# A change to a kernel

A Trainium2 kernel in raw Bass. Each change is traced through the code before it is run; then its result is given, and at the end why.

## The inputs

The reference program's inputs, by name, type and shape:

~~~text
x: float32 [32, 64, 128]
ctx_1024: float32 [32, 1601, 128]
L0_xattn_qkv_w: float32 [384, 128]
L0_xattn_qkv_b: float32 [384]
L0_xattn_sa_out_w: float32 [128, 128]
L0_xattn_sa_out_b: float32 [128]
L0_xattn_in_proj_w: float32 [384, 128]
L0_xattn_in_proj_b: float32 [384]
L0_xattn_mha_out_w: float32 [128, 128]
L0_xattn_mha_out_b: float32 [128]
L0_xattn_lin1_w: float32 [512, 128]
L0_xattn_lin1_b: float32 [512]
L0_xattn_lin2_w: float32 [128, 512]
L0_xattn_lin2_b: float32 [128]
L0_xattn_ln1_g: float32 [128]
L0_xattn_ln1_b: float32 [128]
L0_xattn_ln2_g: float32 [128]
L0_xattn_ln2_b: float32 [128]
L0_xattn_ln3_g: float32 [128]
L0_xattn_ln3_b: float32 [128]
L0_attn_wq: float32 [128, 128]
L0_attn_w_down: float32 [128, 64]
L0_attn_wk_up: float32 [64, 128]
L0_attn_wv_up: float32 [64, 128]
L0_attn_wo: float32 [128, 128]
L0_ffn_gate_weight: float32 [32, 128]
L0_ffn_e_score_correction_bias: float32 [32]
L0_ffn_experts_gate_up: float32 [32, 128, 128]
L0_ffn_experts_down: float32 [32, 128, 64]
L0_ffn_shared_gate_w: float32 [128, 128]
L0_ffn_shared_up_w: float32 [128, 128]
L0_ffn_shared_down_w: float32 [128, 128]
L1_xattn_W_Q: float32 [128, 128]
L1_xattn_b_Q: float32 [128]
L1_xattn_W_K: float32 [128, 128]
L1_xattn_b_K: float32 [128]
L1_xattn_W_V: float32 [128, 128]
L1_xattn_b_V: float32 [128]
L1_xattn_W_O: float32 [128, 128]
L1_xattn_b_O: float32 [128]
L1_attn_Wq: float32 [128, 128]
L1_attn_bq: float32 [128]
L1_attn_Wk: float32 [128, 128]
L1_attn_bk: float32 [128]
L1_attn_Wv: float32 [128, 128]
L1_attn_bv: float32 [128]
L1_attn_Wo: float32 [128, 128]
L1_attn_bo: float32 [128]
L1_attn_Ws1: float32 [128, 64]
L1_attn_bs1: float32 [64]
L1_attn_Ws2: float32 [64, 1]
L1_attn_bs2: float32 [1]
L1_ffn_W_in: float32 [2040, 128]
L1_ffn_b_in: float32 [2040]
L1_ffn_W_out: float32 [128, 2040]
~~~

## The kernel

This version passes the check below. Parts that the changes do not touch are left out, as marked.

~~~python
from contextlib import ExitStack
import numpy as np
import concourse.bass as bass
from concourse import mybir
ALU = mybir.AluOpType
ACT = mybir.ActivationFunctionType
AX = mybir.AxisListType
F32 = mybir.dt.float32
BF16 = mybir.dt.bfloat16
B, S, D, NK = 32, 64, 128, 1601
N = B * S
CH = 512
NC = N // CH
EPS = 1e-5
MASKED = -1e30
E, EI, TOPK, NG, TOPG = 32, 64, 6, 8, 4
GS = E // NG
ROUTE_SCALE = 2.5
TREES, NODES, INNER, LEAVES = 8, 255, 127, 128
FF = 512
SEL_K = 16
RAW = 96
ROWS = 98
TILE = 128
KTILES = [(t * TILE, min(TILE, NK - t * TILE)) for t in range(-(-NK // TILE))]
BIG = 3e38
class Attention:
    def __init__(self, name, heads, cross, masked=False, values_k=D):
        self.name, self.H, self.cross, self.masked, self.values_k = name, heads, cross, masked, values_k
# ... lines 30 to 54 left out
        self.keys = NK if cross else S
# ... lines 56 to 59 left out
        self.NE = len(self.exps)
        self.units = heads // 2
        q4 = -(-NK // 4)
        self.kchunks = [(c * q4, min(q4, NK - c * q4)) for c in range(4)] if cross else []
        self.vjobs = [list(range(i, min(i + 3, len(self.tiles)))) for i in range(0, len(self.tiles), 3)]
        if cross:
            self.mjobs = [[(u, c0, n)] for u in range(self.units) for c0, n in self.kchunks]
        else:
            self.mjobs = [[(u, 0, S) for u in range(self.units)]]
        self.rjobs = self.W // 512
        self.jobs = ([("K", j) for j in range(len(self.kchunks))] + [("V", j) for j in range(len(self.vjobs))]
                     + [("M", j) for j in range(len(self.mjobs))] + [("R", j) for j in range(self.rjobs)])
        self.krows = ROWS + 1 if masked else ROWS
        self.scale = 1.0 / float(np.sqrt(self.d))
    def steps(self):
        K, V, M, R = ([j for j in self.jobs if j[0] == k] for k in "KVMR")
        if not self.cross:
            prep = V + M + [("Z", 0)] + R
            return [("S", 0), ("E", 0)], prep, [("P", 0), ("O", 0)]
        n = self.NE
        early = 1 + (n > 8)
        parts = [[] for _ in range(n)]
        parts[0] = K
        late = V[2:]
        parts[1] = V[:1] if early == 2 else V[:2]
        if early == 2:
            parts[2] = V[1:2]
        first, last = early + 1, n - 2
        for i, m in enumerate(M):
            parts[first + i * (last - first + 1) // len(M)].append(m)
        parts[n - 1] = [("Z", 0)] + late
        return parts, R
    def merged(self, main, prep):
        if not self.cross:
            a, p, z = self.steps()
            return (a if main else []) + (p if prep else []) + (z if main else [])
        parts, R = self.steps()
        out = [("S", 0)] if main else []
        for e in range(self.NE):
            if main:
                out.append(("E", e))
                if e + 1 < self.NE:
                    out.append(("S", e + 1))
            if prep:
                out += parts[e]
            if main:
                out.append(("P", e))
        if main:
            out.append(("O", 0))
        if prep:
            out += R
        return out
    def order(self):
        return [s for s in self.merged(False, True) if s[0] in "KVMR"]
WORK = 3
def bank_plan(att):
    order = att.order()
    count = [0] * WORK
    plan = {}
    for u in range(2):
        for j, job in enumerate(order):
            bank = (u * len(order) + j) % WORK
            plan[(u, job)] = (bank, count[bank], j)
            count[bank] += 1
    return plan, count, len(order)
XA0 = Attention("xa0", 8, True)
SA0 = Attention("sa0", 16, False, masked=True, values_k=64)
XA1 = Attention("xa1", 16, True)
SA1 = Attention("sa1", 16, False, masked=True)
W_PARTS = [("mean", D), ("ones", D), ("c_q", D), ("c_k", D), ("c_v", D), ("c_o", D), ("c_wq", D), ("bias", 64),
           ("m_sel", 8),
           ("xa0_k", D), ("xa0_v", XA0.NV), ("xa0_vb", XA0.NV), ("xa0_o", 2 * D), ("xa0_den", 2 * D),
           ("lin1", FF), ("lin2", FF), ("rope", 2 * S), ("sa0_q", 2 * D), ("down", 64), ("sa0_k", 2 * D),
           ("sa0_v", SA0.NV), ("sa0_vb", SA0.NV), ("sa0_o", 2 * D), ("den16", 2 * D),
# ... lines 134 to 141 left out
W_COLS = _o
B_PARTS = [("ident16", D), ("tree", INNER + LEAVES + 1), ("hm2", 2), ("hm4", 4), ("krow", 4 * S), ("qrow", 16 * S)]
# ... lines 144 to 147 left out
B_COLS = _o
BIASES = ["c_bq", "c_bk", "c_bv", "c_bo", "g1", "b1", "bq0", "bk0", "bo0", "g2", "b2", "l1b0", "l1b1", "l1b2", "l1b3",
          "l2b", "g3", "b3", "bq1", "bk1", "bo1", "s_bq", "s_bk", "s_bo", "bs1", "bs2", "thr0", "thr1"]
BIAS_AT = {n: i for i, n in enumerate(BIASES)}
assert len(BIASES) <= 64
def kernel_body(nc, xT, ctxT, wpack, bpack, experts, picks, trees, outT, stop=99):
    ctx = ExitStack()
    with ctx:
        def sb(name, shape, dt):
            return ctx.enter_context(nc.sbuf_tensor(name, shape, dt))
        sems = {}
        def sem(name):
            if name not in sems:
                sems[name] = ctx.enter_context(nc.semaphore(name))
            return sems[name]
        ps = ctx.enter_context(nc.psum_tensor("ps", [128, 8, 512], F32))
        W = sb("W", [128, W_COLS], F32)
        WB = sb("WB", [128, B_COLS], BF16)
        X = sb("X", [128, N], F32)
        T = sb("T", [128, N], F32)
        ABO = sb("ABO", [128, 10240], F32)
        A = ABO[:, 0:N]
        Bt = ABO[:, N:2 * N]
        C = sb("C", [128, N], F32)
        QS = sb("QS", [128, 4, N], BF16)
        HL = sb("HL", [128, 2, N], BF16)
        CT = sb("CT", [128, 2, NK], F32)
        KST = sb("KST", [128, 2, 4, NK], BF16)
        KSA = KST[:, :, :, :].rearrange("p a g k -> p (a g k)")[:, 0:4 * N].rearrange("p (g n) -> p g n", g=4)
        KSS = sb("KSS", [128, 2, 4, S], BF16)
        V = sb("V", [128, 2, len(KTILES), 144], F32)
        QW = sb("QW", [128, 2, 16 * S], BF16)
        QSL = sb("QSL", [128, 2, 4, S], BF16)
        Pb = sb("Pb", [128, 2, 1024], F32)
        OE = sb("OE", [128, 2, 320], F32)
        MX = sb("MX", [128, 2, 32], F32)
        MG = sb("MG", [128, 2, 8], F32)
        MH = sb("MH", [128, 2, 8, 2], BF16)
        epst = sb("epst", [128, 1], F32)
        DEC = sb("DEC", [128, 2, CH], BF16)
        NSB = sb("NSB", [B, 2, S], BF16)
        def w(name, a=0, b=None, rows=128):
            o, n = W_AT[name]
            return W[0:rows, o + a:o + (n if b is None else b)]
        def wb(name, rows=128):
            o, n = B_AT[name]
            return WB[0:rows, o:o + n]
        def bias(name, rows=128):
            o = W_AT["bias"][0] + BIAS_AT[name]
            return W[0:rows, o:o + 1]
        def ck(t, c):
            return t[:, c * CH:(c + 1) * CH]
        def hi_bank(c):
            return ps[:, 4 + c, :]
        def lo_bank(c):
            return ps[:, c, :]
        def layernorm(role, eng, call, src, dst, ready, gain=None, shift=None):
# ... lines 205 to 207 left out
            SQ, SD = C, C
# ... lines 209 to 239 left out
        def split_rows(role, eng, call, done, stacked, kind):
            stacked_s = sem("stacked")
            if role == "sp":
                eng.wait_ge(done[0], done[1] + NC - 1)
                order = (0, 0, 1) if kind == "q" else (0, 1, 0)
                for g in range(4):
                    for p, part in enumerate(order):
                        eng.dma_start(stacked[32 * p:32 * p + 32, g, :],
                                      HL[32 * g:32 * g + 32, part, :]).then_inc(stacked_s, 16)
            return stacked_s, (call + 1) * 12 * 16
# ... lines 250 to 257 left out
                    eng.wait_ge(pe_s, n + c + 1)
                    nc.scalar.activation(ck(HL[:, 0, :], c), lo_bank(c), ACT.Identity,
                                         bias=bias(bname)).then_inc(hi_s, 1)
                if role == "dve":
                    eng.wait_ge(hi_s, n + c + 1)
                    nc.vector.scalar_tensor_tensor(ck(HL[:, 1, :], c), lo_bank(c), bias(bname), ck(HL[:, 0, :], c),
                                                   ALU.add, ALU.subtract).then_inc(lo_s, 1)
            return lo_s, n + 1
        def attention(role, eng, att, q_ready, src):
            plan, per_pair, n_jobs = bank_plan(att)
            t = att.name
            kind = t if att.cross else "self"
            W_, hg = att.W, att.hg
            Oall = (ABO[:, 6144:6144 + B * att.NO] if att.H == 8 else ABO[:, 0:B * att.NO]).rearrange(
                "p (b o) -> p b o", b=B)
            kst = KST if att.cross else KSS
            s_ctx = [sem(f"{kind}_ctx{i}") for i in range(2)]
            s_q = [sem(f"{kind}_q{i}") for i in range(2)]
            s_kst = [sem(f"{kind}_kst{i}") for i in range(2)]
# ... lines 277 to 296 left out
            def base(s):
                return counted.get(s.name, 0)
            def settled(eng, role):
                eng.sem_inc(sem(f"{role}_settled"), 1)
            def half(b):
                if isinstance(b, int):
                    return b % 2, b // 2
                i, k = b
                return k % 2, i + k // 2
            def val(b):
                return b if isinstance(b, int) else b[0] * 2 + b[1]
            def bank_of(b, job):
                return plan[(half(b)[0], job)][0]
            def filled_at(b, job):
                return val(b) * n_jobs + plan[(half(b)[0], job)][2] + 1
            def freed_at(b, job):
                u, pair = half(b)
                bank, before, _ = plan[(u, job)]
                return pair * per_pair[bank] + before + 1
            def is_first(b, n=1):
                return isinstance(b, int) and b < n
            def pe_step(main, prep, step):
                k, j = step
                if k == "S":
                    b = main
                    u, _ = half(b)
                    slot = (u * att.NE + j) % 2
                    if j == 0:
                        for r in range(att.rjobs):
                            eng.wait_ge(free[bank_of(b, ("R", r))], base(free[bank_of(b, ("R", r))]) + freed_at(b, ("R", r)))
                    if not (is_first(b) and j < 2):
                        eng.wait_ge(exps, base(exps) + val(b) * att.NE + j - 1)
                    for ti, tile in enumerate(att.exps[j]):
                        k0, n = att.tiles[tile]
# ... lines 331 to 337 left out
                if k == "P":
# ... lines 339 to 341 left out
                    if j == 0:
                        last_v = ("V", len(att.vjobs) - 1)
                        for v in range(max(0, last_v[1] - WORK + 1), last_v[1] + 1):
                            eng.wait_ge(free[bank_of(b, ("V", v))], base(free[bank_of(b, ("V", v))]) + freed_at(b, ("V", v)))
                        if not is_first(b):
                            eng.wait_ge(oev, base(oev) + val(b))
                        else:
                            eng.wait_ge(ready, base(ready) + 1)
                    eng.wait_ge(exps, base(exps) + val(b) * att.NE + j + 1)
                    if not att.cross:
                        settled(eng, role)
# ... lines 353 to 356 left out
                            mm = nc.tensor.matmul(
                                ps[32 * quad:32 * quad + m, 4, oc:oc + nh * S], V[0:n, u, tile, v0:v0 + m],
                                Pb[0:n, slot, ti * W_ + h0 * S:ti * W_ + (h0 + nh) * S],
                                start=(tile == 0 and r == 0), stop=(tile == len(att.tiles) - 1),
                                skip_group_check=True, tile_position=(0, 32 * quad))
                    mm.then_inc(pv, 1)
                if k in ("K", "V", "M", "R"):
                    b = prep
                    u, pair = half(b)
                    bank, before, _ = plan[(u, step)]
                    if not (isinstance(b, int) and b // 2 == 0 and before == 0):
                        eng.wait_ge(free[bank], base(free[bank]) + pair * per_pair[bank] + before)
                    pb = ps[:, 5 + bank, :]
                if k == "K":
                    if j == 0:
                        eng.wait_ge(s_ctx[u], base(s_ctx[u]) + pair * 16 + 16)
                    c0, n = att.kchunks[j]
                    nc.tensor.matmul(pb[:, 0:n], w(f"{t}_k"), CT[:, u, c0:c0 + n],
                                     start=True, stop=True).then_inc(filled, 1)
                if k == "V":
                    if j == 0 and not att.cross:
                        eng.wait_ge(s_ctx[u], base(s_ctx[u]) + pair * 16 + 16)
                    if not att.cross:
                        settled(eng, role)
# ... lines 381 to 386 left out
                if k == "M":
                    if j == 0:
                        eng.wait_ge(qbuilt, base(qbuilt) + val(b) + 1)
                        eng.wait_ge(s_kst[u], base(s_kst[u]) + (pair + 1) * 16 * kst_dmas)
                        if att.masked:
                            eng.wait_ge(s_q[u], base(s_q[u]) + (pair + 1) * 16 * q_dmas)
                    rows = att.krows if att.masked else RAW
                    for i, (unit, c0, n) in enumerate(att.mjobs[j]):
# ... lines 395 to 397 left out
                if k == "R":
                    if j == 0:
                        eng.wait_ge(negm, base(negm) + val(b) + 1)
                    for i in range(4):
                        mm = nc.tensor.matmul(ps[96:98, 5 + bank, i * 128:(i + 1) * 128], MH[:, u, j * 4 + i, :],
                                              wb("ident16"), start=True, stop=True, tile_position=(0, 96))
                    mm.then_inc(filled, 1)
            def act_step(main, prep, step):
                k, j = step
                if k == "E":
# ... lines 408 to 412 left out
                    if not (is_first(b, 2) and (b if isinstance(b, int) else 9) * att.NE + j < 2):
                        eng.wait_ge(pv, base(pv) + val(b) * att.NE + j - 1)
                    eng.wait_ge(scores, base(scores) + val(b) * att.NE + j + 1)
                    src_ps = ps[0:n, 2 * slot:2 * slot + 2, :].rearrange("p a c -> p (a c)")[:, 0:cols]
                    nc.scalar.activation(Pb[0:n, slot, 0:cols], src_ps, ACT.Exp, scale=att.scale).then_inc(exps, 1)
                if k == "O":
                    b = main
                    u, pair = half(b)
                    eng.wait_ge(pv, base(pv) + (val(b) + 1) * att.NE)
                    if not is_first(b, 2):
                        eng.wait_ge(s_oout[u], base(s_oout[u]) + pair * 16)
                    nc.scalar.activation(OE[:, u, 0:att.NO], ps[:, 4, 0:att.NO], ACT.Copy).then_inc(oev, 1)
                if k == "K":
# ... lines 426 to 429 left out
                    c0, n = att.kchunks[j]
                    eng.wait_ge(filled, base(filled) + filled_at(b, step))
                    nc.scalar.activation(HL[:, 0, c0:c0 + n], ps[:, 5 + bank_of(b, step), 0:n], ACT.Identity,
                                         bias=bias(f"bk{t[-1]}")).then_inc(khi, 1)
                if k == "R":
                    b = prep
                    u, _ = half(b)
                    eng.wait_ge(filled, base(filled) + filled_at(b, step))
                    nc.scalar.activation(QW[96:98, u, j * 512:(j + 1) * 512], ps[96:98, 5 + bank_of(b, step), :],
                                         ACT.Copy).then_inc(free[bank_of(b, step)], 1)
            def dve_step(main, prep, step):
                k, j = step
                b = prep
# ... lines 443 to 446 left out
                if k == "K":
                    c0, n = att.kchunks[j]
                    eng.wait_ge(khi, base(khi) + val(b) * len(att.kchunks) + j + 1)
                    nc.vector.scalar_tensor_tensor(HL[:, 1, c0:c0 + n], pb[:, 0:n], bias(f"bk{t[-1]}"),
                                                   HL[:, 0, c0:c0 + n], ALU.add, ALU.subtract).then_inc(free[bank], 1)
                if k == "V":
                    eng.wait_ge(filled, base(filled) + filled_at(b, step))
                    if j == 0 and not is_first(b, 2):
                        eng.wait_ge(pv, base(pv) + (val(b) - 1) * att.NE)
                    ts = att.vjobs[j]
                    n = att.tiles[ts[0]][1]
                    nc.vector.tensor_tensor(
                        V[0:n, u, ts[0]:ts[0] + len(ts), 0:att.NV],
                        pb[0:n, 0:len(ts) * att.NV].rearrange("p (t v) -> p t v", t=len(ts)),
                        w(f"{t}_vb")[0:n, :].unsqueeze(1).broadcast_to([n, len(ts), att.NV]),
                        ALU.add).then_inc(free[bank], 1)
                if k == "M":
                    eng.wait_ge(filled, base(filled) + filled_at(b, step))
                    m = len(att.mjobs[j])
                    if j == 0 and not is_first(b, 2):
                        eng.wait_ge(negm, base(negm) + val(b) - 1)
                    src_ps = pb[:, 0:att.mjobs[j][0][2]] if m == 1 else pb[:, 0:m * S].rearrange("p (a c) -> p a c", a=m)
                    nc.vector.reduce_max(MX[:, u, j * m:(j + 1) * m], src_ps, AX.X).then_inc(free[bank], 1)
                if k == "Z":
                    u, pair = half(b)
                    for m in range(max(0, len(att.mjobs) - WORK), len(att.mjobs)):
                        eng.wait_ge(free[bank_of(b, ("M", m))], base(free[bank_of(b, ("M", m))]) + freed_at(b, ("M", m)))
                    top = MX[:, u, 0:att.units]
                    if att.cross:
                        top = MG[:, u, 0:att.units]
                        nc.vector.reduce_max(top, MX[:, u, 0:att.units * 4].rearrange("p (a c) -> p a c", c=4),
                                             AX.X).then_inc(mx, 1)
                        eng.wait_ge(mx, base(mx) + val(b) * 2 + 1)
                    if not is_first(b, 2):
                        for r in range(att.rjobs):
                            bb = b - 2 if isinstance(b, int) else (b[0] - 1, b[1])
                            eng.wait_ge(free[bank_of(b, ("R", r))], base(free[bank_of(b, ("R", r))]) + freed_at(bb, ("R", r)))
                    nc.vector.tensor_scalar(MH[:, u, 0:att.units, 0], top, -1.0, None, ALU.mult).then_inc(mx, 1)
                    eng.wait_ge(mx, base(mx) + ((val(b) + 1) * (2 if att.cross else 1)))
                    nc.vector.scalar_tensor_tensor(MH[:, u, 0:att.units, 1], top, -1.0, MH[:, u, 0:att.units, 0],
                                                   ALU.mult, ALU.subtract).then_inc(negm, 1)
            def pool_item(b):
                u, pair = half(b)
                eng.wait_ge(s_q[u], base(s_q[u]) + (pair + 1) * 16 * q_dmas)
                if not is_first(b, 2):
                    eng.wait_ge(scores, base(scores) + (val(b) - 1) * att.NE)
                settled(eng, role)
                if att.masked:
                    nc.gpsimd.memset(QW[96:98, u, :], 0.0).then_inc(sem(f"{kind}_qz"), 1)
                hm = wb("hm2" if hg == 2 else "hm4", rows=RAW)
                out = QW[0:RAW, u, 0:W_].rearrange("p (g h q) -> p g h q", g=4, h=hg)
                q4 = QSL[0:RAW, u, :, :].unsqueeze(2).broadcast_to([RAW, 4, hg, S])
                m4 = hm.unsqueeze(1).unsqueeze(3).broadcast_to([RAW, 4, hg, S])
                if att.masked:
                    eng.wait_ge(sem(f"{kind}_qz"), base(sem(f"{kind}_qz")) + val(b) + 1)
                nc.gpsimd.tensor_tensor(out, q4, m4, ALU.mult).then_inc(qbuilt, 1)
            def sp_load(b):
                u, pair = half(b)
                if not is_first(b, 2):
                    bb = b - 2 if isinstance(b, int) else (b[0] - 1, b[1])
                    last_v = ("V", len(att.vjobs) - 1)
                    eng.wait_ge(filled, base(filled) + filled_at(bb, last_v))
                    settled(eng, role)
                if att.cross:
                    eng.dma_start(CT[:, u, :], ctxT[val(b)]).then_inc(s_ctx[u], 16)
                else:
                    kk = att.values_k
                    eng.dma_start(CT[0:kk, u, 0:S], src[0:kk, bass.ds(val(b) * S, S)]).then_inc(s_ctx[u], 16)
                if not is_first(b, 2):
                    eng.wait_ge(qbuilt, base(qbuilt) + val(b) - 1)
                    settled(eng, role)
                eng.dma_start(QSL[0:RAW, u, :, :], QS[0:RAW, :, bass.ds(val(b) * S, S)]).then_inc(s_q[u], 16)
                if not att.cross:
                    if not is_first(b, 2):
                        eng.wait_ge(scores, base(scores) + (val(b) - 1) * att.NE)
                        settled(eng, role)
                    eng.dma_start(KSS[0:RAW, u, :, :], KSA[0:RAW, :, bass.ds(val(b) * S, S)]).then_inc(s_kst[u], 16)
                    if mask_dmas:
                        eng.dma_start(KSS[98:99, u, :, :],
                                      nsel[0:1, 0, bass.ds(val(b) * S, S)].unsqueeze(1).broadcast_to([1, 4, S])
                                      ).then_inc(s_kst[u], 16)
                        eng.dma_start(QW[98:99, u, :].rearrange("p (h q) -> p h q", h=16),
                                      nsel[0:1, 1, bass.ds(val(b) * S, S)].unsqueeze(1).broadcast_to([1, 16, S])
                                      ).then_inc(s_q[u], 16)
            def sp_stack(b):
                u, pair = half(b)
                if not is_first(b, 2):
                    eng.wait_ge(scores, base(scores) + (val(b) - 1) * att.NE)
                    settled(eng, role)
                for j in range(max(0, 4 - WORK), 4):
                    eng.wait_ge(free[bank_of(b, ("K", j))], base(free[bank_of(b, ("K", j))]) + freed_at(b, ("K", j)))
                    settled(eng, role)
                for p, part in enumerate((0, 1, 0)):
                    for g in range(4):
                        ins = eng.dma_start(KST[32 * p:32 * p + 32, u, g, :], HL[32 * g:32 * g + 32, part, 0:NK])
                        ins.then_inc(s_kst[u], 16)
            def sp_out(b):
                u, pair = half(b)
                eng.wait_ge(oev, base(oev) + val(b) + 1)
                settled(eng, role)
                eng.dma_start(Oall[:, val(b), :] if isinstance(b, int) else Oall[:, bass.ds(val(b), 1), :],
                              OE[:, u, 0:att.NO] if isinstance(b, int) else OE[:, u, 0:att.NO].unsqueeze(1)
                              ).then_inc(s_oout[u], 16)
# ... lines 550 to 563 left out
                    o, n = B_AT["krow"]
                    eng.dma_start(KSS[98:99, u, :, :].rearrange("p g k -> p (g k)"), WB[0:1, o:o + n]).then_inc(sem("sa0_mask"), 16)
                    o, n = B_AT["qrow"]
                    eng.dma_start(QW[98:99, u, :], WB[0:1, o:o + n]).then_inc(sem("sa0_mask"), 16)
            if role == "pe" and att is SA0:
                eng.wait_ge(sem("sa0_mask"), 64)
            step_of = {"pe": pe_step, "act": act_step, "dve": dve_step}
            if role in step_of:
                f = step_of[role]
                def item(main, prep):
                    for step in att.merged(main is not None, prep is not None):
                        f(main, prep, step)
                item(None, 0)
                item(0, 1)
                item(1, 2)
                with eng.Fori(1, B // 2 - 1) as i:
                    item((i, 0), (i, 1))
                    item((i, 1), (i, 2))
                item(B - 2, B - 1)
                item(B - 1, None)
            if role == "pool":
                pool_item(0)
                pool_item(1)
                with eng.Fori(1, B // 2) as i:
                    pool_item((i, 0))
                    pool_item((i, 1))
            if role == "sp":
                def sp_item(main, prep, load):
                    if load is not None:
                        sp_load(load)
                    if prep is not None and att.cross:
                        sp_stack(prep)
                    if main is not None:
                        sp_out(main)
                sp_load(0)
                sp_item(None, 0, 1)
                sp_item(0, 1, 2)
                sp_item(1, 2, 3)
                with eng.Fori(1, B // 2 - 1) as i:
                    sp_item((i, 0), (i, 1), (i, 2))
                    sp_item((i, 1), (i, 2), (i, 3))
                sp_item(B - 2, B - 1, None)
                sp_item(B - 1, None, None)
            return s_oout
        def attention_out(role, eng, att, call, wname, den, bname, dst, residual):
            t = att.name
            Oall = (ABO[:, 6144:6144 + B * att.NO] if att.H == 8 else ABO[:, 0:B * att.NO]).rearrange(
                "p (b o) -> p b o", b=B)
            s_oout = [sem(f"{t if att.cross else 'self'}_oout{i}") for i in range(2)]
            sel_s, den_s, rec_s, on_s, pe_s, out_s = (sem(f"ao_{k}") for k in ("sel", "den", "rec", "on", "pe", "out"))
            SEL = Pb[:, :, :]
            nb = CH // S
# ... lines 616 to 619 left out
            def sel(r, c):
                return SEL[:, r, (c % 2) * CH:(c % 2 + 1) * CH]
            for c in range(NC):
                if role == "dve":
                    if c == 0:
                        for s in s_oout:
                            eng.wait_ge(s, 16 * B // 2 * (2 if att is SA1 else 1))
                    if c >= 2:
                        eng.wait_ge(pe_s, n + c - 1)
# ... lines 629 to 644 left out
                    for r in range(2):
                        bank = lo_bank(c) if r == 0 else hi_bank(c)
                        eng.wait_ge(den_s, 2 * (n + c) + r + 1)
                        if not (c == 0 and r == 0):
                            eng.wait_ge(on_s, 2 * (n + c) + r)
                        nc.vector.reciprocal(C[:, 0:CH], bank).then_inc(rec_s, 1)
                        eng.wait_ge(rec_s, 2 * (n + c) + r + 1)
                        nc.vector.tensor_tensor(sel(r, c), sel(r, c), C[:, 0:CH], ALU.mult).then_inc(on_s, 1)
# ... lines 653 to 753 left out
        def add_to_stream(role, eng, ready):
            s = sem("l0_added")
            if role == "dve":
                for c in range(NC):
                    eng.wait_ge(ready[0], ready[1] + c)
                    nc.vector.tensor_tensor(ck(X, c), ck(X, c), ck(T, c), ALU.add).then_inc(s, 1)
            return s, 1
# ... lines 761 to 773 left out
                    def tab(k):
                        return W[:, o + k * S:o + (k + 1) * S].unsqueeze(1).broadcast_to([128, nb, S])
# ... lines 776 to 794 left out
        def moe_stage(role, eng, ready):
            s = {k: sem(f"moe_{k}") for k in ("logit", "score", "chain", "parts", "turned", "weights", "gu", "gate",
                                             "hid", "mid", "down", "out")}
            NT = N // 128
            at = [0]
            def area(n):
                at[0] += n
                return ABO[:, at[0] - n:at[0]]
            SC = area(NT * E).rearrange("p (t e) -> p t e", t=NT)
            SFC = area(NT * E).rearrange("p (t e) -> p t e", t=NT)
            GSC = area(NT * 12).rearrange("p (t e) -> p t e", t=NT)
            GM8 = area(NT * 8).rearrange("p (t e) -> p t e", t=NT)
            GR = area(NT * 12).rearrange("p (t e) -> p t e", t=NT)
            GM = area(NT * 8).rearrange("p (t e) -> p t e", t=NT)
            MK = area(NT * 34).rearrange("p (t e) -> p t e", t=NT)
            MK8 = area(NT * 8).rearrange("p (t e) -> p t e", t=NT)
            MR = area(NT * 34).rearrange("p (t e) -> p t e", t=NT)
            TW = area(NT * E).rearrange("p (t e) -> p t e", t=NT)
            SM = area(NT)
            CBS = area(NT * E).bitcast(BF16).rearrange("p (t e) -> p t e", t=NT)
            CTT = HL[0:2 * E, 0, :]
# ... lines 816 to 826 left out
            if role == "dve":
                n = [0]
                def link(ins):
                    n[0] += 1
                    ins.then_inc(s["chain"], 1)
                    eng.wait_ge(s["chain"], n[0])
# ... lines 833 to 857 left out
                link(nc.vector.tensor_copy(CBS[:, :, 0:E], TW))
                nc.vector.tensor_tensor(CBS[:, :, E:2 * E], TW, CBS[:, :, 0:E], ALU.subtract).then_inc(s["parts"], 1)
            if role == "pe":
                eng.wait_ge(s["parts"], 1)
                for t in range(NT):
                    tr = nc.tensor.transpose(ps[0:2 * E, 1 + t // 8, :].bitcast(BF16)[:, t % 8 * 128:(t % 8 + 1) * 128],
# ... lines 864 to 870 left out
            NI = E // 2 + 1
            loads = [sem(f"moe_load{i}") for i in range(2)]
            def ew(item_slot, k):
                if item_slot is None:
                    return w("shared", k * D, (k + 1) * D)
                return CT[:, item_slot, k * D:(k + 1) * D]
            def unit(sweep, item, cc):
                return (item + sweep * NI) * 2 + cc
            def up(sweep, item, slot, cc):
# ... lines 880 to 891 left out
                mm.then_inc(s["gu"], 1)
            def down(sweep, item, slot, cc, last=False):
                c = 2 * sweep + cc
                if slot is None:
                    if sweep:
                        eng.wait_ge(s["out"], cc + 1)
                    nc.tensor.matmul(ps[:, cc, :], w("ident"), ck(X, c), start=True, stop=False)
                eng.wait_ge(s["hid"], unit(sweep, item, cc) + 1)
                nc.tensor.matmul(ps[:, cc, :], ew(slot, 2), Pb[:, 1, cc * CH:(cc + 1) * CH],
                                 start=False, stop=last).then_inc(s["down"], 1)
            def pe_item(sweep, item, slot, prev, prev_slot):
                for cc in range(2):
                    up(sweep, item, slot, cc)
                    down(sweep, prev, prev_slot, cc)
            def act_item(sweep, item):
                for cc in range(2):
                    eng.wait_ge(s["gu"], unit(sweep, item, cc) + 1)
                    nc.scalar.activation(Pb[:, 0, cc * CH:(cc + 1) * CH], ps[:, 2 + cc, :], ACT.Silu
                                         ).then_inc(s["gate"], 1)
            def dve_item(sweep, item, shared=False):
                for cc in range(2):
                    h = Pb[:, 1, cc * CH:(cc + 1) * CH]
                    eng.wait_ge(s["gate"], unit(sweep, item, cc) + 1)
                    if sweep or not (isinstance(item, int) and item == 0):
                        eng.wait_ge(s["down"], unit(sweep, item, cc) - 1)
                    ins = nc.vector.tensor_tensor(h, ps[:, 4 + cc, :], Pb[:, 0, cc * CH:(cc + 1) * CH], ALU.mult)
                    if not shared:
                        ins.then_inc(s["mid"], 1)
                        eng.wait_ge(s["mid"], unit(sweep, item, cc) + 1 - 2 * (sweep + 1))
                        ins = nc.vector.tensor_tensor(h, h, ps[:, 6 + cc, :], ALU.mult)
                    ins.then_inc(s["hid"], 1)
            def sp_item(sweep, item, slot):
                if not isinstance(item, int):
                    eng.wait_ge(s["down"], unit(sweep, item, 0) - 2)
                elif sweep:
                    eng.wait_ge(s["down"], unit(sweep, item, 0) - 4)
                eng.dma_start(CT[:, slot, 0:3 * D], experts[item - 1]).then_inc(loads[slot], 16)
                eng.dma_start(HL[0:2 * E, 1, slot * 128:(slot + 1) * 128], picks[item - 1]).then_inc(loads[slot], 16)
# ... lines 930 to 962 left out
        def tree_stage(role, eng, ready):
            s = {k: sem(f"tree_{k}") for k in ("log", "dec", "acts", "path", "msk", "down", "out")}
            loads = [sem(f"tree_load{i}") for i in range(2)]
            WOFF = (0, INNER, NODES, NODES + D, NODES + 2 * D)
            tree_c = B_AT["tree"][0]
            def tw(slot, k, rows=128, cols=128):
                return CT[0:rows, slot, WOFF[k]:WOFF[k] + cols]
            def unit(sweep, tree, cc):
                return (tree + sweep * TREES) * 2 + cc
            def logits(sweep, tree, slot, cc):
                if cc == 0:
                    eng.wait_ge(loads[slot], sweep * 16 * TREES // 2 + (tree - slot) * 8 + 16)
                x = ck(T, 2 * sweep + cc)
                nc.tensor.matmul(ps[0:INNER, 2 + cc, :], tw(slot, 0, cols=INNER), x, start=True, stop=True)
                nc.tensor.matmul(ps[:, 4 + cc, :], tw(slot, 1), x, start=True, stop=True).then_inc(s["log"], 1)
            def paths(sweep, tree, cc):
                eng.wait_ge(s["dec"], unit(sweep, tree, cc) + 1)
                nc.tensor.matmul(ps[0:INNER, 6, :], WB[0:INNER, tree_c:tree_c + INNER], DEC[0:INNER, cc, :],
                                 start=True, stop=True)
                nc.tensor.matmul(ps[:, 7, :], WB[0:INNER, tree_c + INNER:tree_c + NODES], DEC[0:INNER, cc, :],
                                 start=True, stop=True).then_inc(s["path"], 1)
            def down(sweep, tree, slot, cc, first=False, last=False):
                eng.wait_ge(s["msk"], (unit(sweep, tree, cc) + 1) * 2)
                if first:
                    if sweep:
                        eng.wait_ge(s["out"], cc + 1)
                    nc.tensor.matmul(ps[:, cc, :], w("ident"), ck(X, 2 * sweep + cc), start=True, stop=False)
                nc.tensor.matmul(ps[:, cc, :], tw(slot, 2, rows=INNER), Pb[0:INNER, cc, 0:CH], start=False, stop=False)
                nc.tensor.matmul(ps[:, cc, :], tw(slot, 3), Pb[:, cc, CH:2 * CH], start=False, stop=last
                                 ).then_inc(s["down"], 1)
            def pe_tree(sweep, tree, slot, first=False, last=False):
                logits(sweep, tree, slot, 0)
                if not first:
                    down(sweep, tree - 1, 1 - slot, 1, first=(isinstance(tree, int) and tree == 1))
                paths(sweep, tree, 0)
                logits(sweep, tree, slot, 1)
                down(sweep, tree, slot, 0, first=(isinstance(tree, int) and tree == 0), last=last)
                paths(sweep, tree, 1)
            def biases(slot, leaf, rows):
                return CT[0:rows, slot, WOFF[4] + leaf:WOFF[4] + leaf + 1]
            def act_tree(sweep, tree, slot):
                for cc in range(2):
                    n = unit(sweep, tree, cc)
                    eng.wait_ge(s["log"], n + 1)
                    if sweep or not (isinstance(tree, int) and tree == 0):
                        eng.wait_ge(s["down"], n - 1)
                    nc.scalar.activation(Pb[0:INNER, cc, 0:CH], ps[0:INNER, 2 + cc, :], ACT.Silu,
                                         bias=biases(slot, 0, INNER))
                    nc.scalar.activation(Pb[:, cc, CH:2 * CH], ps[:, 4 + cc, :], ACT.Silu, bias=biases(slot, 1, 128)
                                         ).then_inc(s["acts"], 1)
            def dve_tree(sweep, tree, slot):
                for cc in range(2):
                    n = unit(sweep, tree, cc)
                    eng.wait_ge(s["acts"], n + 1)
                    nc.vector.tensor_scalar(DEC[0:INNER, cc, :], ps[0:INNER, 2 + cc, :], biases(slot, 0, INNER), 0.0,
                                            ALU.add, ALU.is_gt).then_inc(s["dec"], 1)
                    eng.wait_ge(s["path"], n + 1)
                    for k, rows, thr in ((0, INNER, "thr0"), (1, 128, "thr1")):
                        h = Pb[0:rows, cc, k * CH:(k + 1) * CH]
                        nc.vector.scalar_tensor_tensor(h, ps[0:rows, 6 + k, :], bias(thr, rows), h, ALU.is_ge,
                                                       ALU.mult).then_inc(s["msk"], 1)
            def sp_tree(sweep, tree, slot):
                if sweep or not isinstance(tree, int):
                    eng.wait_ge(s["down"], unit(sweep, tree, 0) - 2)
                eng.dma_start(CT[:, slot, 0:WOFF[4] + 2], trees[tree]).then_inc(loads[slot], 16)
# ... lines 1028 to 1062 left out
        def choice_stage(role, eng, ready):
# ... lines 1064 to 1081 left out
            IM = C[0:B, 0:S]
            TOP = [C[0:B, 64 + 8 * i:72 + 8 * i] for i in range(2)]
            LEFT = [C[0:B, 128 + S * i:128 + S * (i + 1)] for i in range(2)]
# ... lines 1085 to 1179 left out
        def _(eng):
            program("pe", eng)
        @block.vector
        def _(eng):
            program("dve", eng)
        @block.scalar
        def _(eng):
            program("act", eng)
        @block.gpsimd
        def _(eng):
            program("pool", eng)
        @block.sync
        def _(eng):
            res, s = program("sp", eng)
            stored = sem("stored")
            eng.wait_ge(s[0], s[1] + NC - 1)
            eng.dma_start(outT, res[:, :]).then_inc(stored, 16)
            eng.wait_ge(stored, 16)
def _values(att, wv, bv):
    wa = np.zeros((wv.shape[0], att.NV), wv.dtype)
    ba = np.zeros((128, att.NV), wv.dtype)
    for r, quad, h0, nh, v0, oc in att.groups:
        for i in range(nh):
            a, h = v0 + i * (att.d + 1), h0 + i
            wa[:, a:a + att.d] = wv[:, h * att.d:(h + 1) * att.d]
            if bv is not None:
                ba[:, a:a + att.d] = bv[h * att.d:(h + 1) * att.d][None, :]
            ba[:, a + att.d] = 1.0
    return wa, ba
def _outputs(att, wo):
    out = np.zeros((128, 2, D), wo.dtype)
    for r, quad, h0, nh, v0, oc in att.groups:
        for i in range(nh):
            a = 32 * quad + i * (att.d + 1)
            out[a:a + att.d, r] = wo[(h0 + i) * att.d:(h0 + i + 1) * att.d]
    return out.reshape(128, 2 * D)
def _denominators(att):
    out = np.zeros((128, 2, D), np.float32)
    for r in range(2):
        source = [att.d] * 128
        for rr, quad, h0, nh, v0, oc in att.groups:
            if rr == r:
                for m in range(32):
                    i = min(m // (att.d + 1), nh - 1)
                    source[32 * quad + m] = 32 * quad + i * (att.d + 1) + att.d
        for m, k in enumerate(source):
            out[k, r, m] = 1.0
    return out.reshape(128, 2 * D)
def _tree_paths():
    path = np.zeros((128, NODES + 1), np.float32)
    need = np.zeros(NODES, np.float32)
    for n in range(NODES):
        k = n
        while k > 0:
            parent, right = (k - 1) // 2, (k - 1) % 2
            path[parent, n] = 1.0 if right else -1.0
            need[n] += right
            k = parent
    return path, need - 0.5
def kernel(**inputs):
# ... lines 1240 to 1247 left out
    def put(name, a):
        o, n = W_AT[name]
        a = np.asarray(a)
        assert a.shape[1] == n, (name, a.shape, n)
        wp[:a.shape[0], o:o + n] = a
    bs = np.zeros((128, 64), z)
    def put_bias(name, a):
        bs[:len(a), BIAS_AT[name]] = a
# ... lines 1256 to 1287 left out
    pair = (np.arange(D) % d) // 2
# ... lines 1289 to 1355 left out
    def put16(name, a):
        o, n = B_AT[name]
        bp[:a.shape[0], o:o + n] = a
# ... lines 1359 to 1364 left out
    put16("krow", np.tile(page, 4)[None, :])
    put16("qrow", np.tile((1.0 - page) * MASKED, 16)[None, :])
    nc = _bacc.Bacc("TRN2", target_bir_lowering=False, num_devices=1)
    arrays, args = {}, []
    for name, a in (("xT", xT), ("ctxT", ctxT), ("wpack", wp), ("bpack", bp), ("experts", experts), ("picks", picks),
# ... lines 1370 to 1372 left out
        args.append(nc.dram_tensor(name, a.shape, mybir.dt.from_np(a.dtype), kind="ExternalInput").ap())
    args.append(nc.dram_tensor("outT", (D, N), F32, kind="ExternalOutput").ap())
# ... lines 1375 to 1378 left out
~~~

## The check

Each version is built for the chip and then run in the instruction-level simulator with its race detector on. The run must end, and the outputs must be finite and agree with the reference within bounds. A version can fail by a data race, a semaphore race, a deadlock, NaN or inf, wrong values, a read of memory that it has not written, or a refusal by the build. The simulator fills memory that was never written with NaN and refuses most reads of bytes that still belong to an earlier tile.

## Change 1, to the kernel above

~~~diff
--- before.py
+++ after.py
@@ -67,41 +67,34 @@
         else:
             self.mjobs = [[(u, 0, S) for u in range(self.units)]]
         self.rjobs = self.W // 512
+        self.nk = len(self.kchunks)
         self.jobs = ([("K", j) for j in range(len(self.kchunks))] + [("V", j) for j in range(len(self.vjobs))]
                      + [("M", j) for j in range(len(self.mjobs))] + [("R", j) for j in range(self.rjobs)])
         self.krows = ROWS + 1 if masked else ROWS
         self.scale = 1.0 / float(np.sqrt(self.d))
-    def steps(self):
+    def merged(self, main, prep, keys):
         K, V, M, R = ([j for j in self.jobs if j[0] == k] for k in "KVMR")
         if not self.cross:
-            prep = V + M + [("Z", 0)] + R
-            return [("S", 0), ("E", 0)], prep, [("P", 0), ("O", 0)]
+            return (([("S", 0), ("E", 0)] if main else []) + (V + M + [("Z", 0)] + R if prep else [])
+                    + ([("P", 0), ("O", 0)] if main else []))
         n = self.NE
-        early = 1 + (n > 8)
         parts = [[] for _ in range(n)]
-        parts[0] = K
-        late = V[2:]
-        parts[1] = V[:1] if early == 2 else V[:2]
-        if early == 2:
-            parts[2] = V[1:2]
-        first, last = early + 1, n - 2
+        last = n - 2
+        for i, v in enumerate(V):
+            parts[min(i, n - 1)].append(v)
         for i, m in enumerate(M):
-            parts[first + i * (last - first + 1) // len(M)].append(m)
-        parts[n - 1] = [("Z", 0)] + late
-        return parts, R
-    def merged(self, main, prep):
-        if not self.cross:
-            a, p, z = self.steps()
-            return (a if main else []) + (p if prep else []) + (z if main else [])
-        parts, R = self.steps()
+            parts[1 + i * last // len(M)].append(m)
+        parts[n - 1].append(("Z", 0))
         out = [("S", 0)] if main else []
-        for e in range(self.NE):
+        for e in range(n):
             if main:
                 out.append(("E", e))
-                if e + 1 < self.NE:
+                if e + 1 < n:
                     out.append(("S", e + 1))
             if prep:
                 out += parts[e]
+            if keys and e == n - 2:
+                out += K
             if main:
                 out.append(("P", e))
         if main:
@@ -109,11 +102,9 @@
         if prep:
             out += R
         return out
-    def order(self):
-        return [s for s in self.merged(False, True) if s[0] in "KVMR"]
 WORK = 3
 def bank_plan(att):
-    order = att.order()
+    order = [s for s in att.merged(False, True, True) if s[0] in "KVMR"]
     count = [0] * WORK
     plan = {}
     for u in range(2):
@@ -121,7 +112,13 @@
             bank = (u * len(order) + j) % WORK
             plan[(u, job)] = (bank, count[bank], j)
             count[bank] += 1
-    return plan, count, len(order)
+    lead = [0] * WORK
+    first = []
+    for j in range(att.nk):
+        bank = plan[(1, ("K", j))][0]
+        first.append((bank, lead[bank]))
+        lead[bank] += 1
+    return plan, count, len(order), lead, first
 XA0 = Attention("xa0", 8, True)
 SA0 = Attention("sa0", 16, False, masked=True, values_k=64)
 XA1 = Attention("xa1", 16, True)
@@ -264,7 +261,7 @@
                                                    ALU.add, ALU.subtract).then_inc(lo_s, 1)
             return lo_s, n + 1
         def attention(role, eng, att, q_ready, src):
-            plan, per_pair, n_jobs = bank_plan(att)
+            plan, per_pair, n_jobs, lead, first_keys = bank_plan(att)
             t = att.name
             kind = t if att.cross else "self"
             W_, hg = att.W, att.hg
@@ -305,14 +302,34 @@
                 return k % 2, i + k // 2
             def val(b):
                 return b if isinstance(b, int) else b[0] * 2 + b[1]
+            def cycle(b, job):
+                if job[0] != "K":
+                    return b
+                return b - 1 if isinstance(b, int) else (b[0], b[1] - 1)
+            def at_lead(b, job):
+                return job[0] == "K" and isinstance(b, int) and b == 0
+            def after_last_keys(b, job):
+                return job[0] == "R" and isinstance(b, int) and b == B - 1
             def bank_of(b, job):
-                return plan[(half(b)[0], job)][0]
+                if at_lead(b, job):
+                    return first_keys[job[1]][0]
+                return plan[(half(cycle(b, job))[0], job)][0]
             def filled_at(b, job):
-                return val(b) * n_jobs + plan[(half(b)[0], job)][2] + 1
+                if at_lead(b, job):
+                    return job[1] + 1
+                c = cycle(b, job)
+                keys = att.nk if after_last_keys(b, job) else 0
+                return att.nk + val(c) * n_jobs + plan[(half(c)[0], job)][2] + 1 - keys
+            def held_before(b, job):
+                if at_lead(b, job):
+                    return first_keys[job[1]][1]
+                u, pair = half(cycle(b, job))
+                bank, before, _ = plan[(u, job)]
+                if after_last_keys(b, job):
+                    before -= sum(plan[(u, ("K", j))][0] == bank for j in range(att.nk))
+                return lead[bank] + pair * per_pair[bank] + before
             def freed_at(b, job):
-                u, pair = half(b)
-                bank, before, _ = plan[(u, job)]
-                return pair * per_pair[bank] + before + 1
+                return held_before(b, job) + 1
             def is_first(b, n=1):
                 return isinstance(b, int) and b < n
             def pe_step(main, prep, step):
@@ -363,9 +380,10 @@
                 if k in ("K", "V", "M", "R"):
                     b = prep
                     u, pair = half(b)
-                    bank, before, _ = plan[(u, step)]
-                    if not (isinstance(b, int) and b // 2 == 0 and before == 0):
-                        eng.wait_ge(free[bank], base(free[bank]) + pair * per_pair[bank] + before)
+                    bank = bank_of(b, step)
+                    before = held_before(b, step)
+                    if not (isinstance(before, int) and before == 0):
+                        eng.wait_ge(free[bank], base(free[bank]) + before)
                     pb = ps[:, 5 + bank, :]
                 if k == "K":
                     if j == 0:
@@ -570,17 +588,19 @@
             step_of = {"pe": pe_step, "act": act_step, "dve": dve_step}
             if role in step_of:
                 f = step_of[role]
-                def item(main, prep):
-                    for step in att.merged(main is not None, prep is not None):
-                        f(main, prep, step)
-                item(None, 0)
-                item(0, 1)
-                item(1, 2)
+                def item(main, prep, keys):
+                    for step in att.merged(main is not None, prep is not None, keys is not None):
+                        f(main, keys if step[0] == "K" else prep, step)
+                if att.cross:
+                    item(None, None, 0)
+                item(None, 0, 1)
+                item(0, 1, 2)
+                item(1, 2, 3)
                 with eng.Fori(1, B // 2 - 1) as i:
-                    item((i, 0), (i, 1))
-                    item((i, 1), (i, 2))
-                item(B - 2, B - 1)
-                item(B - 1, None)
+                    item((i, 0), (i, 1), (i, 2))
+                    item((i, 1), (i, 2), (i, 3))
+                item(B - 2, B - 1, None)
+                item(B - 1, None, None)
             if role == "pool":
                 pool_item(0)
                 pool_item(1)
@@ -588,22 +608,22 @@
                     pool_item((i, 0))
                     pool_item((i, 1))
             if role == "sp":
-                def sp_item(main, prep, load):
-                    if load is not None:
-                        sp_load(load)
-                    if prep is not None and att.cross:
-                        sp_stack(prep)
+                def sp_item(main, ahead):
+                    if ahead is not None:
+                        sp_load(ahead)
+                        if att.cross:
+                            sp_stack(ahead)
                     if main is not None:
                         sp_out(main)
-                sp_load(0)
-                sp_item(None, 0, 1)
-                sp_item(0, 1, 2)
-                sp_item(1, 2, 3)
+                sp_item(None, 0)
+                sp_item(None, 1)
+                sp_item(0, 2)
+                sp_item(1, 3)
                 with eng.Fori(1, B // 2 - 1) as i:
-                    sp_item((i, 0), (i, 1), (i, 2))
-                    sp_item((i, 1), (i, 2), (i, 3))
-                sp_item(B - 2, B - 1, None)
-                sp_item(B - 1, None, None)
+                    sp_item((i, 0), (i, 2))
+                    sp_item((i, 1), (i, 3))
+                sp_item(B - 2, None)
+                sp_item(B - 1, None)
             return s_oout
         def attention_out(role, eng, att, call, wname, den, bname, dst, residual):
             t = att.name
~~~

### Trace

1. The diff, in order.
 - `steps` and `order` go; `merged(main, prep, keys)` places V[i] in part i, M in parts 1..n-2, Z in part n-1 and K after part n-2. `self.nk` is new.
 - `bank_plan` takes its order from `merged(False, True, True)` and also returns `lead` and `first`.
 - `attention` gains `cycle`, `at_lead`, `after_last_keys` and `held_before`. It rewrites `bank_of`, `filled_at` and `freed_at` (`filled`, `free[0..2]`, PSUM banks 5..7).
 - `pe_step` takes its bank and wait count from these.
 - `item` gains `keys`, with a lead `item(None, None, 0)`. K runs two batches ahead of main (CT, HL, KST, `khi`, `s_ctx`, `s_kst`).
 - `sp_item(main, ahead)` issues load and stack for the same batch.

2. Order of jobs. The score slots suggest XA0 has 7 exp groups and XA1 13; the exact lists are in the left-out part of `__init__`. There are 13 key tiles, so `vjobs` has 5 entries and V sits in parts 0..4. The largest M part is 1 + (len-1)*(n-2)//len, at most n-2. Therefore only Z and R follow K. With n = 7, part 5 holds M13..M15; with n = 13, part 11 holds M30, M31 and part 10 ends in M29. In both cases the last three M jobs are adjacent in bank order and cover all three banks, which is what Z's `len(att.mjobs) - WORK` loop needs.

3. Are the lead counts right? XA0 has 4+5+16+1 = 26 jobs. The lead K0..K3 use the banks of plan[(1, K)]: four consecutive positions, so K3 shares K0's bank and `first_keys[3]` carries 1 for it. `filled_at(0, K_j)` is j+1. Cycle 0 then starts at nk + position + 1, with V0 being 5. K of batch 1 maps through `cycle` to half(0), inside cycle 0, where `item(None, 0, 1)` puts it. Closed by `return lead[bank] + pair * per_pair[bank] + before`.

4. A middle trip: i=1 has main 2, prep 3, keys 4. `cycle((1,2), K)` is (1,1), so u=1, pair=1, the cycle of prep 3. The second half has keys (1,3) -> (1,2), so u=0, pair=2, the cycle of prep 4. Both agree with the issue order. The last loop trip, i=14, ends with prep 30, keys 31.

5. The last cycle: `item(30, 31, None)` lacks four K jobs. Could R(31) wait for a release that never comes? `after_last_keys` is true for integer 31, so `before` loses the K jobs of that bank and `filled_at` loses nk. V and M precede K and need no correction. S(31) asks `freed_at(31, R)` with integer 31 and gets the same correction.

6. Totals matter where `base` adds counts of an earlier call; the cross layers' semaphores carry the layer's own name, so for them this is only a check of the balance. Per bank the total is lead + 16*per_pair minus the last cycle's K jobs. Those lie in half 1, exactly what `lead` counts, so the total stays 16*per_pair; `filled` stays 32*n_jobs. How `counted` is updated is left out, but the sums it would need are unchanged.

7. CT. `sp_load(b)` waits for `filled_at(b-2, last_v)`. K(b-2) was issued an item before V(b-2), so last V is still the last reader of CT[u]. V in a cross layer has no `s_ctx` wait of its own; K(b), earlier in PE program order, has waited for `pair * 16 + 16`.

8. KST. `sp_stack(b)` overwrites half u while main is b-2. Can it overtake score matmuls? Its wait `scores >= (val(b) - 1) * NE` covers every S(b-2), and M(b-2) precedes them on PE; the Trainium skill's tensor-engine page states that matmuls complete in program order. Meanwhile M(b-1) reads the other half. The free waits on K1..K3 cover all three banks, and K0 lies below K3.

9. HL is single. Stack(b-1) reads it and K(b) rewrites it. The ACT wait before K at j == 0 is in the part of `act_step` left out; it receives b = keys through the same parameter. DVE's write of HL[:, 1] is behind `khi`. Printed lines show no order broken here. DVE's setting of `bank` and `pb` is likewise left out, while ACT visibly uses `bank_of`.

10. Start by hand. SP: load 0, stack 0 (needs K(0)), load 1, stack 1 (needs K(1)), load 2, stack 2, out 0. PE: K(0) after load 0; V(0); M(0) after stack 0 and pool_item(0); K(1) after load 1; R(0). None depends on something later. Load 2 needs V(0) filled and qbuilt 1, both reached. Stack 2 needs scores NE and K(2), both in `item(0, 1, 2)` before O(0), so SP then reaches `sp_out(0)`.

11. Does K block a middle item? PE K3 waits for DVE's K0, that for ACT's K0, which follows E(n-2). E(n-2) needs S(n-2) and P(n-4), both issued before K. Load b+2 stands behind out b-1, which needs only O(b-1). M(b+1) needs stack b+1, issued in SP's previous item. No cycle is found. At the tail, SP's loop ends with load 31, matching the last K.

12. V and P. V0 of prep waits for `pv` at (val-1)*NE, the P steps of b-2, already in the past. P(b, 0) waits for the last three V frees. DVE executes V0 and V1 earlier in its FIFO, and each of their banks is reused by M or K, before which PE waited for the earlier free. That orders all five V jobs before P.

13. Could an early DMA increment meet an old wait? Stack b+2 increments `s_kst[u]` only after scores of b, which follow PE's M(b) wait. Load b+2 increments `s_ctx[u]` only after V(b), which follows K(b)'s wait. An ACT wait for stack b+1 inside K(b+2) precedes K(b+3), which stack b+3 requires. These are ordered.

14. Self attention: nk = 0, `lead` is zero, `first_keys` is empty and `after_last_keys` subtracts zero. SP emits load 0, load 1, load 2, out 0, load 3, out 1, the same sequence as before. For XA1, KSA aliases both KST halves, and stack 1 now comes early. It still waits for K(1) on PE, which follows PE's SA0 waits on the copies out of KSA.

15. Wait types: `isinstance(before, int) and before == 0` skips only true first uses; loop pairs are expressions and always wait.

16. Balance: the riskiest new access is the early stack into KST[u] while batch b-2 is main, closed by the `scores` wait; the lead and tail counts cancel. The forecast is a pass, with some doubt left for the unseen bank and HL lines.

Verdict before the run: it passes the check (chance of passing: 85 in 100).

### Result

The version passed the check.

## Why change 1 passed

A near version deadlocked:

~~~text
DeadlockException: Deadlock detected!
simulate(): machine quiescent with 10 timeline(s) still parked — deadlock:
  Core 0: PE waits for ACT, ACT waits for PE.
  The program has branches, so an instruction said to be still to come may never run.
  Core 0: PE is stuck at I-1542 (EventSemaphore, just before kernel.py:415): xa0_free0 (Sem136) is 287 and must be >= 288. ACT I-8052 (Activation, kernel.py:451) would add 1, but ACT is stuck at it.
  Core 0: ACT is stuck at I-8052 (Activation, kernel.py:451): xa0_filled (Sem135) is 831 and must be >= 836. PE I-1546 (Matmult, kernel.py:415) would add 1, but comes 4 instructions after I-1542, where PE is stuck.
[cut]
~~~

From that version to this one:

~~~diff
--- before.py
+++ after.py
@@ -309,4 +309,6 @@
             def at_lead(b, job):
                 return job[0] == "K" and isinstance(b, int) and b == 0
+            def after_last_keys(b, job):
+                return job[0] == "R" and isinstance(b, int) and b == B - 1
             def bank_of(b, job):
                 if at_lead(b, job):
@@ -317,5 +319,6 @@
                     return job[1] + 1
                 c = cycle(b, job)
-                return att.nk + val(c) * n_jobs + plan[(half(c)[0], job)][2] + 1
+                keys = att.nk if after_last_keys(b, job) else 0
+                return att.nk + val(c) * n_jobs + plan[(half(c)[0], job)][2] + 1 - keys
             def held_before(b, job):
                 if at_lead(b, job):
@@ -323,4 +326,6 @@
                 u, pair = half(cycle(b, job))
                 bank, before, _ = plan[(u, job)]
+                if after_last_keys(b, job):
+                    before -= sum(plan[(u, ("K", j))][0] == bank for j in range(att.nk))
                 return lead[bank] + pair * per_pair[bank] + before
             def freed_at(b, job):
~~~

The riskiest place is the last R of a cross layer. K now runs one batch ahead of the other prep jobs, so `item(B - 2, B - 1, None)` issues no K, while `plan` still places four K jobs before R.

For XA0 the order is 5 V, 16 M, 4 K, 1 R, so `n_jobs` is 26. In half 1 the K jobs hold positions 47 to 50, on banks 2, 0, 1, 2, and R holds 51 on bank 0. `lead` is therefore [1, 1, 2]. Uncorrected, R(31) waits for free0 >= 1 + 15*18 + 17 = 288 and filled >= 4 + 31*26 + 25 + 1 = 836.

The near version's message shows exactly this: PE stuck with `xa0_free0` at 287 needing 288, ACT with `xa0_filled` at 831 needing 836. R's own increment would only give 832.

`before -= sum(plan[(u, ("K", j))][0] == bank for j in range(att.nk))` removes the one absent K on bank 0, giving 287. `keys = att.nk if after_last_keys(b, job) else 0` lowers 836 to 832. V and M precede K and need no correction.

The deciding rule comes from the code and the message: a wait may count only increments that the program issues.

On a chip. No chip run of this version is shown, and a pass in the simulator leaves that open.

The trace in hindsight. The forecast was right. Step 5 decided it: it asked whether R(31) waits for a release that never comes and closed that with `after_last_keys`. Step 6 confirmed the balance: 4 + 32*26 - 4 = 832 for XA0's `filled`. Steps 9 and 13 rested on the ACT wait before K, which is left out; step 9 also left DVE's `bank` and `pb` open, and step 2 took 7 and 13 exp groups from an unprinted list. The pass settles the bank and HL doubts for the simulator. The message bears out 26 jobs with K and then R last, since the computed 288 and 836 match it; those numbers would be the same for any group count of 6 or more, so they do not confirm the 7.

To carry over. When a pipelined stage is moved one item ahead and semaphore counts come from a per-cycle plan, recompute the waits of every job that follows that stage in the last cycle, where its instructions are no longer issued.
